# A change to a kernel

A Trainium2 kernel in raw Bass. Each change is traced through the code before it is run; then its result is given, and at the end why.

## The inputs

From the reference program:

~~~python
kernel_name = 'mk_perceiver_d1_seqx_r8_d3f6a2'
~~~

The reference program's inputs, by name, type and shape:

~~~text
x: float32 [1, 128, 512]
ctx_4096: float32 [1, 2048, 512]
mask_BxSxS2_ff0: float32 [1, 128, 2048]
L0_xattn_wq: float32 [512, 4096]
L0_xattn_wk: float32 [512, 1024]
L0_xattn_wv: float32 [512, 1024]
L0_xattn_wo: float32 [4096, 512]
L0_attn_in_proj_w: float32 [18560, 512]
L0_attn_conv_w: float32 [10240, 1, 4]
L0_attn_conv_b: float32 [10240]
L0_attn_dt_bias: float32 [128]
L0_attn_A_log: float32 [128]
L0_attn_D: float32 [128]
L0_attn_norm_weight: float32 [8192]
L0_attn_out_proj_w: float32 [512, 8192]
L0_ffn_weight_quantized: int32 [131072]
L0_ffn_weight_scales: float32 [512, 32]
L0_ffn_weight_zero_points: int32 [512, 32]
L0_ffn_bias: float32 [512]
~~~

## The kernel

This version passes the check below. Parts that the changes do not touch are left out, as marked.

~~~python
from contextlib import ExitStack
import numpy as np
import concourse.bass as bass
from concourse import mybir
F32 = mybir.dt.float32
F32R = mybir.dt.float32r
I32 = mybir.dt.int32
ALU = mybir.AluOpType
ACT = mybir.ActivationFunctionType
X_AXIS = mybir.AxisListType.X
P = 128
DM = 512
KC = DM // P
SK = 2048
KB = SK // 512
KT = SK // P
G = 8
HG = 4
DH = 128
# ... lines 20 to 30 left out
PAIRS = (slice(0, KC // 2), slice(KC // 2, KC))
# ... lines 32 to 37 stand in the diff
    if not isinstance(count, int) or count > 0:
# ... lines 39 to 41 left out
def build(nc, x, mask, ctx_t, rope_k_cos, rope_k_sin, rope_q_cos, rope_q_sin, wk, wv, wq, wo, w_dt, w_bc,
          w_hs, w_gate, w_out, conv_w, conv_b, dt_bias, a_log, d_skip, norm_w, q_packed, q_scale, q_zero,
          q_bias, out):
    with ExitStack() as whole:
        def sb(name, shape, dt=F32, scope=whole):
            return scope.enter_context(nc.sbuf_tensor(name, shape, dt))
# ... lines 48 to 55 left out
        ident = sb("ident", [P, P])
        ones = sb("ones", [P, P])
        upper = sb("upper", [P, P])
        ones_r = sb("ones_r", [P, P], F32R)
# ... lines 60 to 64 left out
        attn = ExitStack()
        ctx_hi = sb("ctx_hi", [P, KC, SK], F32R, attn)
# ... lines 67 to 72 stand in the diff
        sin_k = sb("sin_k", [P, SK], F32, attn)
        mask_sb = sb("mask_sb", [P, SK], F32, attn)
        pt_hi_01 = sb("pt_hi_01", [P, 2, 512], F32R, attn)
        pt_lo_01 = sb("pt_lo_01", [P, 2, 512], F32R, attn)
        third = ExitStack()
        sb("rope_a_first", [P, 512], F32, third)
        pt_hi_2 = sb("pt_hi_2", [P, 512], F32R, third)
# ... lines 80 to 102 stand in the diff
        cos_q = sb("cos_q", [P, DH // 2], F32, attn)
        sin_q = sb("sin_q", [P, DH // 2], F32, attn)
        block_max = sb("block_max", [P, HG, KB], F32, attn)
        neg_max = sb("neg_max", [P, HG], F32, attn)
        row_sum = sb("row_sum", [P, HG], F32, attn)
        inv_hi = sb("inv_hi", [P, HG], F32R, attn)
# ... lines 109 to 114 stand in the diff
        attn_lo = sb("attn_lo", [P, HG, P], F32R, output)
# ... lines 116 to 122 stand in the diff
        mam = ExitStack()
        arriving = ExitStack()
# ... lines 125 to 173 left out
        bank = [whole.enter_context(nc.psum_tensor(f"bank{i}", [P, 512], F32)) for i in range(8)]
        ring_a = bank[0:4]
        ring_b = bank[4:6]
        pv_bank, oq_bank = bank[6], bank[7]
        inv_sum, inv_lo = oq_bank[:, 0:HG], oq_bank[:, HG:2 * HG]
        dt_bank = bank[1]
# ... lines 180 to 197 stand in the diff
            bc_act_ready aT_mm step_decay_ready decay_rows_stored decay_in0 decay_in1 same_step_ready scan_ready g_mm gm_ready
# ... lines 199 to 203 left out
        s = {n: whole.enter_context(nc.semaphore(n)) for n in names}
# ... lines 205 to 210 stand in the diff
        @block.sync
        def _(sp):
            sp.dma_start(xres[:, :], x).then_inc(s["x_in"], 16)
            sp.dma_start(wk_raw[:, :, :], wk[0]).then_inc(s["wk_in"], 16)
            def load_context(b):
                sp.dma_start(ctx_raw[:, b, :, :], ctx_t[:, :, b * 512:(b + 1) * 512]).then_inc(ctx_in[b], 16)
            def load_rope_k(b):
                blk = slice(b * 512, (b + 1) * 512)
                sp.dma_start(cos_k[:, blk], rope_k_cos[:, blk]).then_inc(rope_k_in[b], 16)
# ... lines 220 to 260 stand in the diff
            sp.dma_start(w_dt_sb[:, :, :], w_dt).then_inc(s["dt_in"], 16)
# ... lines 262 to 307 left out
        def _(pe):
            def pairs(dst, left_hi, left_lo, right_hi, right_lo, first, last):
                pe.matmul(dst, left_hi, right_hi, start=first, stop=False)
                pe.matmul(dst, left_hi, right_lo, start=False, stop=False)
                return pe.matmul(dst, left_lo, right_hi, start=False, stop=last)
# ... lines 313 to 317 left out
            def first_head(g):
                return isinstance(g, int) and g == 0
            def project_k_block(g, b):
                if b == 0:
                    pe.wait_ge(s["wk_lo_ready"], g + 1)
                if not first_head(g):
                    pe.wait_ge(s["scores_masked"], HG * KB * g - KB + b + 1)
                for c in range(KC):
                    if first_head(g):
                        pe.wait_ge(s["ctx_lo_ready"], 2 * b + c // 2 + 1 if b < 2 else b + 3)
                    last = pairs(ring_a[b][:, :], wk_hi[:, c, :], wk_lo[:, c, :],
                                 ctx_hi[:, c, b * 512:(b + 1) * 512], ctx_lo[:, c, b * 512:(b + 1) * 512],
                                 c == 0, c == KC - 1)
                last.then_inc(s["kproj_ready"], 1)
# ... lines 332 to 400 stand in the diff
                    pe.wait_ge(s["last_exp"], t // 4 + 1)
# ... lines 402 to 404 left out
                last.then_inc(s["pT_mm"], 1)
            def attend(g, last_head):
                for t in range(KT + 2):
# ... lines 408 to 426 stand in the diff
                        last = pairs(pv_bank[:, :], v_hi[:, j, :], v_lo[:, j, :], pt_hi[j % 3], pt_lo[j % 3],
                                     j == 0, j == KT - 1)
                last.then_inc(s["pv_ready"], 1)
            def project_out(g):
                pe.wait_ge(s["wo_lo_ready"], g + 1)
                pe.wait_ge(s["attn_lo_ready"], g + 1)
                for h in range(HG):
                    last = pairs(oq_bank[:, :], attn_hi[:, h, :], attn_lo[:, h, :], wqo_hi[:, h, :], wqo_lo[:, h, :],
                                 h == 0, h == HG - 1)
# ... lines 436 to 464 stand in the diff
                for h in range(HG):
                    pe.wait_ge(s["attn_lo_ready"], G + h // 2)
# ... lines 467 to 590 left out
        def _(act):
# ... lines 592 to 600 stand in the diff
                    .then_inc(s["attn_hi_ready"], 1)
            def q_high(g):
                act.wait_ge(s["qT_mm"], g + 1)
                act.activation(qT_hi[:, :, :].rearrange("p h t -> p (h t)"), ring_b[0][:, :], ACT.Copy)\
# ... lines 605 to 642 stand in the diff
                        continue
                    act.activation(probs[:, h, :], probs[:, h, :], ACT.Exp, bias=neg_max[:, h:h + 1],
# ... lines 645 to 652 stand in the diff
                    act.activation(pt_hi[t % 3], ring_b[(t + 1) % 2][:, :], ACT.Copy).then_inc(s["pt_hi_ready"], 1)
# ... lines 654 to 661 stand in the diff
            act.wait_ge(first_ctx_in[0], 16)
            ctx_high(0, PAIRS[0])
            act.wait_ge(s["xnT_mm"], 1)
            act.activation(qx_hi[:, :, :].rearrange("p c t -> p (c t)"), oq_bank[:, :], ACT.Copy)\
# ... lines 666 to 699 stand in the diff
                act.wait_ge(s["attn_out_ready"], G + i)
                act.activation(attn_hi[:, 2 * i:2 * i + 2, :].rearrange("p h t -> p (h t)"),
                               probs[:, 1, 256 * i:256 * (i + 1)], ACT.Copy).then_inc(s["attn_hi_ready"], 1)
# ... lines 703 to 803 left out
        def _(dve):
            def half_stats(n, half):
                if n > 1:
                    dve.wait_ge(s["xres_half_added"], 2 * (n - 2) + half + 1)
                dve.bn_stats(stats[:, half, :], xres[:, HALVES[half]]).then_inc(s["norm_stats"], 1)
            def layer_norm(n):
                dve.wait_ge(s["norm_stats"], 2 * n)
                dve.bn_aggr(mean_var[:, :], stats[:, :, :].rearrange("p a b -> p (a b)")).then_inc(s["norm_agg"], 1)
# ... lines 812 to 870 stand in the diff
                        keep_wait_apart(dve)
                        dve.tensor_tensor_reduce(
                            out=probs[:, h, b * 512:(b + 1) * 512], in0=ring_a[b][:, :],
                            in1=mask_sb[:, b * 512:(b + 1) * 512], scale=1.0, scalar=LOWEST, op0=ALU.add, op1=ALU.max,
# ... lines 875 to 883 stand in the diff
                    dve.wait_ge(s["last_exp"], KB)
                    dve.tensor_reduce(row_sum[:, HG - 1:HG], block_max[:, HG - 1, :], X_AXIS, ALU.add)\
# ... lines 886 to 889 left out
                dve.tensor_scalar(inv_hi[:, :], inv_sum, 1.0, None, ALU.mult).then_inc(s["inv_hi_ready"], 1)
# ... lines 891 to 898 stand in the diff
                dve.wait_ge(s["pT_mm"], KT * g + 1)
                dve.tensor_tensor(diag_lo, ident[:, :].unsqueeze(1).broadcast_to([P, HG, P]),
                                  inv_lo.unsqueeze(2).broadcast_to([P, HG, P]), ALU.mult)\
                    .then_inc(s["diag_ready"], 1)
            def pt_low(g, last_head):
                for t in range(KT):
                    dve.wait_ge(s["pt_hi_ready"], KT * g + t + 1)
                    dve.tensor_tensor(pt_lo[t % 3], ring_b[(t + 1) % 2][:, :], pt_hi[t % 3].bitcast(F32), ALU.subtract)\
                        .then_inc(s["pt_lo_ready"], 1)
                    if t == sum_steps(last_head)[0]:
# ... lines 909 to 914 stand in the diff
                dve.tensor_tensor(probs[:, 1, 0:512], pv_bank[:, :], probs[:, 2, 0:512], ALU.mult)\
                    .then_inc(s["attn_out_ready"], 1)
            def add_out(g):
                dve.wait_ge(s["oproj_ready"], g + 1)
# ... lines 919 to 929 left out
            def ctx_low(b, i, pieces=slice(0, KC)):
                dve.wait_ge(s["ctx_hi_ready"], i)
                dve.tensor_tensor(ctx_lo[:, pieces, b * 512:(b + 1) * 512], ctx_raw[:, b, pieces, :],
                                  ctx_hi[:, pieces, b * 512:(b + 1) * 512].bitcast(F32), ALU.subtract)\
                    .then_inc(s["ctx_lo_ready"], 1)
            def first_k_rotate(b):
                dve.wait_ge(rope_k_in[b], 32)
                k_rotate(0, b)
            ctx_low(0, 1, PAIRS[0])
            dve.wait_ge(s["qx_hi_ready"], 1)
            dve.tensor_tensor(qx_lo[:, :, :].rearrange("p c t -> p (c t)"), oq_bank[:, :],
# ... lines 941 to 974 stand in the diff
            for i in range(2):
                two = slice(256 * i, 256 * (i + 1))
                dve.tensor_tensor(probs[:, 1, two], pv_bank[:, two], probs[:, 2, two], ALU.mult)\
                    .then_inc(s["attn_out_ready"], 1)
            for i in range(2):
                two = slice(2 * i, 2 * i + 2)
# ... lines 981 to 1050 left out
            def scan_decay(n, i):
                dve.wait_ge(decay_in[i], 16 * n + 16)
                for j in range(2):
                    heads = decay[:, i, 4 * j:4 * j + 4, :].rearrange("p h l -> p (h l)")
                    dve.tensor_tensor_scan(heads, heads, same_step_bank[:, :], 0.0, ALU.mult, ALU.max)\
                        .then_inc(s["scan_ready"], 1)
            def decay_products(n, i):
                for j in range(2):
                    heads = decay[:, i, 4 * j:4 * j + 4, :].rearrange("p h l -> p (h l)")
# ... lines 1060 to 1070 left out
            def scale_weights():
                dve.wait_ge(s["digits_off"], KC)
                for o in range(KC):
                    last = dve.tensor_tensor(weights[:, o, :].rearrange("p (g k) -> p g k", g=QG),
# ... lines 1075 to 1162 left out
        def _(pool):
# ... lines 1164 to 1168 left out
            def split_weight(raw, hi, lo, arrived, hi_done, lo_done, g):
                pool.wait_ge(arrived, 16 * (g + 1))
                keep_wait_apart(pool)
                pool.tensor_copy(hi[:, :, :], raw[:, :, :]).then_inc(hi_done, 1)
# ... lines 1173 to 1189 stand in the diff
                    .then_inc(done, 1)
            pool.memset(half_neg[:, :], -0.5).then_inc(s["consts_ready"], 1)
            pool.memset(ones[:, :], 1.0).then_inc(s["consts_ready"], 1)
            pool.wait_ge(s["consts_ready"], 2)
            pool.tensor_copy(ones_r[:, :], ones[:, :]).then_inc(s["ones_r_ready"], 1)
            pool.affine_select(out=ident[:, :], in_=ones[:, :], compare_op=ALU.is_equal, fill=0.0, base=0,
                               pattern=[[-1, P]], channel_multiplier=1).then_inc(s["consts_ready"], 1)
            pool.affine_select(out=upper[:, :], in_=ones[:, :], compare_op=ALU.is_ge, fill=0.0, base=0,
# ... lines 1198 to 1212 stand in the diff
                pool.tensor_tensor(w_out_lo[:, i, :, :], w_out_sb[:, i, :, :], w_out_hi[:, i, :, :].bitcast(F32),
                                   ALU.subtract).then_inc(s["wout_lo_ready"], 1)
# ... lines 1215 to 1247 left out
def _rope_tables():
    freq = _F(1.0) / _F(10000.0) ** (np.arange(0, DH, 2, dtype=_F) / _F(DH))
    angle = np.arange(SK, dtype=_F)[:, None] * freq[None, :].astype(_F)
    cos, sin = np.cos(angle.astype(np.float64)), np.sin(angle.astype(np.float64))
# ... lines 1252 to 1298 left out
~~~

## The check

Each version is built for the chip and then run in the instruction-level simulator with its race detector on. The run must end, and the outputs must be finite and agree with the reference within bounds. A version can fail by a data race, a semaphore race, a deadlock, NaN or inf, wrong values, a read of memory that it has not written, or a refusal by the build. The simulator fills memory that was never written with NaN and refuses most reads of bytes that still belong to an earlier tile. The race detector takes semaphore waits and drains, with what follows from them, as order. Queue order serves between TensorE's matmuls and transposes, except in the row-tile case below; on another engine it does not order a compute instruction's write after an earlier compute instruction's read, whatever the distance. It also counts as data races, when nothing orders them, two engines on one PSUM bank and 32-partition quadrant, reads included; two matmuls from different row tiles of one tiling mode into one bank and quadrant; and two Pool instructions in which different Q7 cores both read or both write the same 16 partitions, the cores being counted from each operand's start partition. A wait on an engine's compute instruction covers its earlier compute instructions. Most reads of SBUF or PSUM bytes last written under another tensor's name are refused, padding included.

## Change 1, to the kernel above

~~~diff
--- before.py
+++ after.py
@@ -32,6 +32,9 @@
 HALVES = (slice(0, DM // 2), slice(DM // 2, DM))
 EPS = 1e-5
 LOWEST = -3.4028234663852886e38
+ROPE_STEPS = (3, 5, 7, 9)
+def rope_slot(b):
+    return 1 if b == 0 else 0
 def sum_steps(last_head):
     return (11, 12, 14, 15) if last_head else (1, 4, 7, 8)
 def at_least(eng, sem, count):
@@ -67,6 +70,13 @@
         ctx_lo = sb("ctx_lo", [P, KC, SK], F32R, attn)
         k_hi = sb("k_hi", [P, SK], F32R, attn)
         k_lo = sb("k_lo", [P, SK], F32R, attn)
+        first_half = ExitStack()
+        wva_hi = sb("wva_hi", [P, KC, HG * DH], F32R, first_half)
+        arriving = ExitStack()
+        wva_raw = sb("wva_raw", [P, KC, HG * DH], F32, arriving)
+        arriving.close()
+        wva_lo = sb("wva_lo", [P, KC, HG * DH], F32R, first_half)
+        first_half.close()
         v_hi = sb("v_hi", [P, KT, DH], F32R, attn)
         v_lo = sb("v_lo", [P, KT, DH], F32R, attn)
         cos_k = sb("cos_k", [P, SK], F32, attn)
@@ -80,23 +90,17 @@
         sb("rope_b_first", [P, 512], F32, third)
         pt_lo_2 = sb("pt_lo_2", [P, 512], F32R, third)
         third.close()
-        diagonal = ExitStack()
-        diag_hi = sb("diag_hi", [P, HG, P], F32R, diagonal)
-        diagonal.close()
         rope_a = sb("rope_a", [P, 2, 512], F32, attn)
         rope_b = sb("rope_b", [P, 2, 512], F32, attn)
         pt_hi = [pt_hi_01[:, 0, :], pt_hi_01[:, 1, :], pt_hi_2[:, :]]
         pt_lo = [pt_lo_01[:, 0, :], pt_lo_01[:, 1, :], pt_lo_2[:, :]]
         wqo_hi = sb("wqo_hi", [P, KC, 512], F32R, attn)
         wk_hi = sb("wk_hi", [P, KC, DH], F32R, attn)
-        wv_hi = sb("wv_hi", [P, KC, DH], F32R, attn)
         arriving = ExitStack()
         wk_raw = sb("wk_raw", [P, KC, DH], F32, arriving)
-        wv_raw = sb("wv_raw", [P, KC, DH], F32, arriving)
         wqo_raw = sb("wqo_raw", [P, KC, 512], F32, arriving)
         arriving.close()
         wk_lo = sb("wk_lo", [P, KC, DH], F32R, attn)
-        wv_lo = sb("wv_lo", [P, KC, DH], F32R, attn)
         wqo_lo = sb("wqo_lo", [P, KC, 512], F32R, attn)
         qT_hi = sb("qT_hi", [P, HG, P], F32R, attn)
         qT_lo = sb("qT_lo", [P, HG, P], F32R, attn)
@@ -109,6 +113,13 @@
         stage = ExitStack()
         ctx_raw = sb("ctx_raw", [P, KB, KC, 512], F32, stage)
         stage.close()
+        second_half = ExitStack()
+        wvb_hi = sb("wvb_hi", [P, KC, HG * DH], F32R, second_half)
+        arriving = ExitStack()
+        wvb_raw = sb("wvb_raw", [P, KC, HG * DH], F32, arriving)
+        arriving.close()
+        wvb_lo = sb("wvb_lo", [P, KC, HG * DH], F32R, second_half)
+        second_half.close()
         output = ExitStack()
         sb("probs_of_three", [P, HG - 1, SK], F32, output)
         attn_hi = sb("attn_hi", [P, HG, P], F32R, output)
@@ -116,7 +127,7 @@
         output.close()
         turned = ExitStack()
         probs_r = sb("probs_r", [P, HG, SK], F32R, turned)
-        diag_lo = probs_r[:, :, 0:P]
+        diag_lo, diag_hi = probs_r[:, :, 0:P], probs_r[:, :, P:2 * P]
         turned.close()
         probs = sb("probs", [P, HG, SK], F32, attn)
         attn.close()
@@ -180,18 +191,20 @@
         bc_bank = [bank[0], bank[2], bank[3], bank[4]]
         last_step_bank = bank[1][:, MH:MH + P]
         same_step_bank = bank[7]
+        v_bank = [bank[5], bank[6]]
+        v_store = [nc.dram_tensor(f"v_{part}", (G // HG, KT, P, HG * DH), F32).ap() for part in ("high", "low")]
         decay_rows = nc.dram_tensor("decay_rows", (CH, HC * P), F32).ap()
         gm_bank = [bank[1], bank[5]]
         def ygT_bank(t, last_chunk):
             return bank[3] if last_chunk and t >= 2 else bank[4]
         def hs_bank(n, i):
             return bank[6] if isinstance(n, int) and n == 0 and i == 1 else bank[0]
-        names = """consts_ready ones_r_ready x_in mask_in tables_in bias_in wk_in wv_in
+        names = """consts_ready ones_r_ready x_in mask_in tables_in bias_in wk_in wva_in wvb_in v_in v_out0 v_out1
             wq_in wo_in out_stored xres_half_added norm_stats norm_agg norm_eps norm_rstd xn_ready xnT_mm xnT_ready
-            qx_hi_ready qx_lo_ready first_wq_hi first_wq_lo wq_hi_ready wq_lo_ready wo_hi_ready wo_lo_ready
-            attn_hi_ready attn_lo_ready ctx_hi_ready ctx_lo_ready wk_hi_ready wk_lo_ready wv_hi_ready wv_lo_ready
+            qx_hi_ready qx_lo_ready wq_hi_ready wq_lo_ready wo_hi_ready wo_lo_ready
+            attn_hi_ready attn_lo_ready ctx_hi_ready ctx_lo_ready wk_hi_ready wk_lo_ready wva_hi_ready wva_lo_ready wvb_hi_ready wvb_lo_ready
             kproj_ready krope_mul krope_add k_hi_ready k_lo_ready qproj_ready qrope_mul qrope_add qT_mm qT_hi_ready
-            qT_lo_ready vproj_ready v_copied vT_mm v_hi_ready v_lo_ready scores_ready scores_masked neg_max_ready
+            qT_lo_ready v_mm v_hi_ready v_lo_ready scores_ready scores_masked neg_max_ready
             probs_ready pT_mm pt_hi_ready pt_lo_ready pv_ready inv_sum_ready inv_hi_ready inv_lo_ready diag_ready
             bcast_mm bcast_ready attn_out_ready oproj_ready res_added small_in dequant_in dt_in gate_in0 gate_in1
             hs_in0 hs_in1 wout_in0 wout_in1 dt_mm dt_step dt_act neg_a a_dt_ready bc_mm bc_tap bc_tap_added bc_conv
@@ -205,6 +218,7 @@
         first_ctx_in = [whole.enter_context(nc.semaphore(f"first_ctx_in{i}")) for i in range(2)]
         ctx_in = [whole.enter_context(nc.semaphore(f"ctx_in{b}")) for b in range(KB)]
         rope_k_in = [whole.enter_context(nc.semaphore(f"rope_k_in{b}")) for b in range(KB)]
+        v_out = [s["v_out0"], s["v_out1"]]
         gate_in, hs_in, wout_in, decay_in = ([s[f"{n}{i}"] for i in range(2)]
                                              for n in ("gate_in", "hs_in", "wout_in", "decay_in"))
         block = whole.enter_context(nc.Block())
@@ -220,41 +234,60 @@
                 sp.dma_start(sin_k[:, blk], rope_k_sin[:, blk]).then_inc(rope_k_in[b], 16)
             for i, two in enumerate(PAIRS):
                 sp.dma_start(ctx_raw[:, 0, two, :], ctx_t[:, two, 0:512]).then_inc(first_ctx_in[i], 16)
-            sp.dma_start(wqo_raw[:, :, :], wq[0]).then_inc(s["wq_in"], 16)
+            for h in range(HG):
+                sp.dma_start(wva_raw[:, :, h * DH:(h + 1) * DH], wv[h]).then_inc(s["wva_in"], 16)
             load_context(1)
-            sp.dma_start(cos_q[:, :], rope_q_cos).then_inc(s["tables_in"], 16)
-            sp.dma_start(sin_q[:, :], rope_q_sin).then_inc(s["tables_in"], 16)
             load_rope_k(0)
-            sp.dma_start(wv_raw[:, :, :], wv[0]).then_inc(s["wv_in"], 16)
             load_context(2)
             load_rope_k(1)
             load_context(3)
+            sp.dma_start(wqo_raw[:, :, :], wq[0]).then_inc(s["wq_in"], 16)
+            sp.dma_start(cos_q[:, :], rope_q_cos).then_inc(s["tables_in"], 16)
+            sp.dma_start(sin_q[:, :], rope_q_sin).then_inc(s["tables_in"], 16)
             load_rope_k(2)
             load_rope_k(3)
             sp.dma_start(mask_sb[:, :], mask).then_inc(s["mask_in"], 16)
+            sp.wait_ge(s["ctx_lo_ready"], 4)
+            for h in range(HG):
+                sp.dma_start(wvb_raw[:, :, h * DH:(h + 1) * DH], wv[HG + h]).then_inc(s["wvb_in"], 16)
+            def store_v(tile):
+                half, t = tile // KT, tile % KT
+                sp.wait_ge(s["v_lo_ready"], tile + 1)
+                for store, part in zip(v_store, (pt_hi, pt_lo)):
+                    sp.dma_start(store[half, t, :, :], part[tile % 2].bitcast(F32)).then_inc(v_out[tile % 2], 16)
+            def load_v(half, h):
+                for store, part in zip(v_store, (v_hi, v_lo)):
+                    sp.dma_start(part[:, :, :].bitcast(F32), store[half, :, :, h * DH:(h + 1) * DH].rearrange("t p d -> p t d"))\
+                        .then_inc(s["v_in"], 16)
+            for tile in range(KT):
+                store_v(tile)
+            sp.wait_ge(s["kproj_ready"], KB)
+            sp.dma_start(wk_raw[:, :, :], wk[1]).then_inc(s["wk_in"], 16)
+            for slot in range(2):
+                sp.wait_ge(v_out[slot], 32 * KT // 2)
+            load_v(0, 0)
+            for tile in range(KT, 2 * KT):
+                store_v(tile)
             sp.wait_ge(s["qproj_ready"], 1)
             sp.dma_start(wqo_raw[:, :, :], wq[1]).then_inc(s["wq_in"], 16)
-            sp.wait_ge(s["kproj_ready"], KB)
-            sp.dma_start(wk_raw[:, :, :], wk[1]).then_inc(s["wk_in"], 16)
-            sp.wait_ge(s["vproj_ready"], KB)
-            sp.dma_start(wv_raw[:, :, :], wv[1]).then_inc(s["wv_in"], 16)
-            with sp.Fori(2, G) as g:
-                sp.wait_ge(s["qproj_ready"], g)
-                sp.dma_start(wqo_raw[:, :, :], wo[g - 2]).then_inc(s["wo_in"], 16)
-                sp.wait_ge(s["kproj_ready"], KB * g)
-                sp.dma_start(wk_raw[:, :, :], wk[g]).then_inc(s["wk_in"], 16)
-                sp.wait_ge(s["vproj_ready"], KB * g)
-                sp.dma_start(wv_raw[:, :, :], wv[g]).then_inc(s["wv_in"], 16)
-                sp.wait_ge(s["oproj_ready"], g - 1)
-                sp.dma_start(wqo_raw[:, :, :], wq[g]).then_inc(s["wq_in"], 16)
-            sp.wait_ge(s["qproj_ready"], G)
-            sp.dma_start(wqo_raw[:, :, :], wo[G - 2]).then_inc(s["wo_in"], 16)
-            sp.wait_ge(s["oproj_ready"], G - 1)
+            for slot in range(2):
+                sp.wait_ge(v_out[slot], 32 * KT)
+            for g in range(G - 1):
+                sp.wait_ge(s["qproj_ready"], g + 2)
+                sp.dma_start(wqo_raw[:, :, :], wo[g]).then_inc(s["wo_in"], 16)
+                if g + 2 < G:
+                    sp.wait_ge(s["kproj_ready"], KB * (g + 2))
+                    sp.dma_start(wk_raw[:, :, :], wk[g + 2]).then_inc(s["wk_in"], 16)
+                sp.wait_ge(s["pv_ready"], g + 1)
+                load_v((g + 1) // HG, (g + 1) % HG)
+                sp.wait_ge(s["oproj_ready"], g + 1)
+                if g + 2 < G:
+                    sp.dma_start(wqo_raw[:, :, :], wq[g + 2]).then_inc(s["wq_in"], 16)
             sp.dma_start(wqo_raw[:, :, :], wo[G - 1]).then_inc(s["wo_in"], 16)
             def load_decay(c, slot):
                 sp.dma_start(decay[:, slot, :, :].rearrange("p h l -> p (h l)"),
                              decay_rows[c, :].partition_broadcast(P)).then_inc(decay_in[slot], 16)
-            sp.wait_ge(s["vproj_ready"], KB * G)
+            sp.wait_ge(s["kproj_ready"], KB * G)
             for i in range(BCC):
                 ring, sem = (w_gate_sb, gate_in) if i < 2 else (w_out_sb, wout_in)
                 sp.dma_start(ring[:, i % 2, :, :], w_bc[i]).then_inc(sem[i % 2], 16)
@@ -332,69 +365,48 @@
             def project_q(g):
                 if first_head(g):
                     pe.wait_ge(s["qx_lo_ready"], 1)
+                pe.wait_ge(s["wq_lo_ready"], g + 1)
                 for c in range(KC):
-                    if first_head(g) and c == 0:
-                        pe.wait_ge(s["first_wq_lo"], 1)
-                    elif c == (2 if first_head(g) else 0):
-                        pe.wait_ge(s["wq_lo_ready"], g + 1)
                     last = pairs(oq_bank[:, :], qx_hi[:, c, :], qx_lo[:, c, :], wqo_hi[:, c, :], wqo_lo[:, c, :],
                                  c == 0, c == KC - 1)
                 last.then_inc(s["qproj_ready"], 1)
             def transpose_q(g):
                 pe.wait_ge(s["qrope_add"], g + 1)
                 if not first_head(g):
-                    pe.wait_ge(s["v_lo_ready"], KB * g - 1)
+                    pe.wait_ge(s["pt_lo_ready"], KT * (g - 1))
                 for h in range(HG):
-                    last = pe.transpose(ring_b[0][:, h * P:(h + 1) * P], rope_a[:, 0, h * P:(h + 1) * P], ident[:, :])
+                    last = pe.transpose(ring_b[0][:, h * P:(h + 1) * P], rope_a[:, 1, h * P:(h + 1) * P], ident[:, :])
                 last.then_inc(s["qT_mm"], 1)
-            def project_qk_and_first_v(g):
-                project_k_block(g, 0)
-                project_q(g)
-                project_k_block(g, 1)
-                transpose_q(g)
-                project_k_block(g, 2)
-                project_k_block(g, 3)
-                project_v_block(g, 0)
-            def project_v_block(g, b):
-                if b == 0:
-                    pe.wait_ge(s["wv_lo_ready"], g + 1)
-                pe.wait_ge(s["krope_mul"], KB * g + b + 1)
+            def project_v(tile):
+                t = tile % KT
+                if tile < KT:
+                    right_hi, right_lo = wva_hi, wva_lo
+                else:
+                    right_hi, right_lo = wvb_hi, wvb_lo
+                    pe.wait_ge(s["wvb_lo_ready"], 1)
+                if tile >= 2:
+                    pe.wait_ge(s["v_lo_ready"], tile - 1)
                 for c in range(KC):
-                    last = pairs(ring_a[b][:, :], wv_hi[:, c, :], wv_lo[:, c, :],
-                                 ctx_hi[:, c, b * 512:(b + 1) * 512], ctx_lo[:, c, b * 512:(b + 1) * 512],
-                                 c == 0, c == KC - 1)
-                last.then_inc(s["vproj_ready"], 1)
-            def transpose_v_block(g, b):
-                pe.wait_ge(s["v_copied"], KB * g + b + 1)
-                if b == 0:
-                    if first_head(g):
-                        pe.wait_ge(s["qT_lo_ready"], 1)
-                    else:
-                        pe.wait_ge(s["pt_lo_ready"], KT * g)
-                if b >= 2:
-                    pe.wait_ge(s["v_lo_ready"], KB * g + b - 1)
-                for t in range(4):
-                    last = pe.transpose(ring_b[b % 2][:, t * P:(t + 1) * P], rope_b[:, b % 2, t * P:(t + 1) * P],
-                                        ident[:, :])
-                last.then_inc(s["vT_mm"], 1)
-            def scores(g):
+                    if tile == 0:
+                        pe.wait_ge(s["wva_lo_ready"], c // 2 + 1)
+                    keys = slice(t * P, (t + 1) * P)
+                    last = pairs(v_bank[tile % 2][:, :], ctx_hi[:, c, keys], ctx_lo[:, c, keys], right_hi[:, c, :],
+                                 right_lo[:, c, :], c == 0, c == KC - 1)
+                last.then_inc(s["v_mm"], 1)
+            def scores(g, heads):
                 pe.wait_ge(s["qT_lo_ready"], g + 1)
-                for h in range(HG):
+                for h in heads:
                     for b in range(KB):
                         j = KB * h + b
                         if h == 0:
                             pe.wait_ge(s["k_lo_ready"], KB * g + b + 1)
-                            pe.wait_ge(s["v_copied"], KB * g + b + 1)
                         else:
                             pe.wait_ge(s["scores_masked"], HG * KB * g + j - KB + 1)
                         pairs(ring_a[b][:, :], qT_hi[:, h, :], qT_lo[:, h, :], k_hi[:, b * 512:(b + 1) * 512],
                               k_lo[:, b * 512:(b + 1) * 512], True, True).then_inc(s["scores_ready"], 1)
-                    if h == 0:
-                        transpose_v_block(g, KB - 1)
             def transpose_probs(g, t, last_head):
                 if t == 0:
                     pe.wait_ge(s["probs_ready"], HG * (g + 1) - last_head)
-                    pe.wait_ge(s["v_lo_ready"], KB * (g + 1))
                 elif t >= 2:
                     pe.wait_ge(s["pt_lo_ready"], KT * g + t - 1)
                 if last_head and t % 4 == 0:
@@ -408,19 +420,19 @@
                     if t == 1 and not last_head:
                         pe.wait_ge(s["qT_lo_ready"], g + 2)
                     if t == 2 and not last_head:
-                        project_v_block(g + 1, 1)
+                        project_k_block(g + 1, KB - 1)
+                    if t == 2:
+                        pe.wait_ge(s["v_in"], 32 * (g + 1))
                     if t < KT:
                         transpose_probs(g, t, last_head)
                     if t == sum_steps(last_head)[2]:
                         if first_head(g) or not isinstance(g, int):
                             pe.wait_ge(s["ones_r_ready"], 1)
                         pe.wait_ge(s["diag_ready"], g + 1)
-                        pe.matmul(oq_bank[:, :].rearrange("p (h t) -> p h t", h=HG), ones_r[:, :], diag_hi[:, :, :],
+                        pe.matmul(oq_bank[:, :].rearrange("p (h t) -> p h t", h=HG), ones_r[:, :], diag_hi,
                                   start=True, stop=False)
                         pe.matmul(oq_bank[:, :].rearrange("p (h t) -> p h t", h=HG), ones_r[:, :], diag_lo,
                                   start=False, stop=True).then_inc(s["bcast_mm"], 1)
-                    if t == KT + 1 and not last_head:
-                        project_v_block(g + 1, 2)
                     if t >= 2:
                         j = t - 2
                         pe.wait_ge(s["pt_lo_ready"], KT * g + j + 1)
@@ -436,29 +448,28 @@
                 last.then_inc(s["oproj_ready"], 1)
             pe.wait_ge(s["consts_ready"], 4)
             transpose_norm(1)
-            project_k_block(0, 0)
-            project_q(0)
-            project_k_block(0, 1)
-            transpose_q(0)
-            project_v_block(0, 0)
-            project_k_block(0, 2)
-            project_v_block(0, 1)
-            project_k_block(0, 3)
-            project_v_block(0, 2)
-            project_v_block(0, 3)
-            transpose_v_block(0, 0)
-            transpose_v_block(0, 1)
-            transpose_v_block(0, 2)
+            for b in range(KB):
+                project_k_block(0, b)
+                for t in range(4):
+                    project_v(4 * b + t)
+            for t in range(KT):
+                if t == KT // 2:
+                    project_q(0)
+                if t == 3 * KT // 4:
+                    transpose_q(0)
+                project_v(KT + t)
+            scores(0, range(1))
             with pe.Fori(0, G - 1) as g:
-                scores(g)
-                project_qk_and_first_v(g + 1)
+                scores(g, range(1, HG))
+                project_k_block(g + 1, 0)
+                project_k_block(g + 1, 1)
+                project_q(g + 1)
+                project_k_block(g + 1, 2)
+                transpose_q(g + 1)
                 attend(g, False)
-                transpose_v_block(g + 1, 0)
-                project_v_block(g + 1, 3)
-                transpose_v_block(g + 1, 1)
+                scores(g + 1, range(1))
                 project_out(g)
-                transpose_v_block(g + 1, 2)
-            scores(G - 1)
+            scores(G - 1, range(1, HG))
             attend(G - 1, True)
             pe.wait_ge(s["wo_lo_ready"], G)
             for dst, cols in zip((oq_bank, bank[0]), HALVES):
@@ -592,9 +603,6 @@
             def wq_high(g):
                 act.wait_ge(s["wq_in"], 16 * (g + 1))
                 act.activation(wqo_hi[:, :, :], wqo_raw[:, :, :], ACT.Copy).then_inc(s["wq_hi_ready"], 1)
-            def wo_high(g):
-                act.wait_ge(s["wo_in"], 16 * (g + 1))
-                act.activation(wqo_hi[:, :, :], wqo_raw[:, :, :], ACT.Copy).then_inc(s["wo_hi_ready"], 1)
             def attn_high(g):
                 act.wait_ge(s["attn_out_ready"], g + 1)
                 act.activation(attn_hi[:, :, :].rearrange("p h t -> p (h t)"), probs[:, 1, 0:512], ACT.Copy)\
@@ -605,38 +613,21 @@
                     .then_inc(s["qT_hi_ready"], 1)
             def k_high(g, b):
                 act.wait_ge(s["krope_add"], KB * g + b + 1)
-                act.activation(k_hi[:, b * 512:(b + 1) * 512], rope_a[:, (b + 1) % 2, :], ACT.Copy)\
+                act.activation(k_hi[:, b * 512:(b + 1) * 512], rope_a[:, rope_slot(b), :], ACT.Copy)\
                     .then_inc(s["k_hi_ready"], 1)
-            def q_and_k_high(g):
-                k_high(g, 0)
-                q_high(g)
-                k_high(g, 1)
-                wo_high(g - 1)
-                k_high(g, 2)
-                k_high(g, 3)
-            def v_copy(g, b):
-                act.wait_ge(s["vproj_ready"], KB * g + max(b, 2 * (b % 2)) + 1)
-                act.wait_ge(s["krope_add"], KB * g + KB)
-                if b >= 2:
-                    act.wait_ge(s["vT_mm"], KB * g + b - 1)
-                act.activation(rope_b[:, b % 2, :], ring_a[b][:, :], ACT.Copy).then_inc(s["v_copied"], 1)
-            def v_high(g, b):
-                act.wait_ge(s["vT_mm"], KB * g + b + 1)
-                act.activation(v_hi[:, 4 * b:4 * b + 4, :].rearrange("p t d -> p (t d)"), ring_b[b % 2][:, :],
-                               ACT.Copy).then_inc(s["v_hi_ready"], 1)
-            def v_rest(g):
-                for b in range(KB - 1):
-                    v_high(g, b)
-                    if b == 0 and not (isinstance(g, int) and g == 0):
-                        attn_high(g - 1)
-                    if b + 2 < KB:
-                        v_copy(g, b + 2)
+            def v_high(tile):
+                act.wait_ge(s["v_mm"], tile + 1)
+                if tile >= 2:
+                    act.wait_ge(v_out[tile % 2], 32 * (tile // 2))
+                act.activation(pt_hi[tile % 2], v_bank[tile % 2][:, :], ACT.Copy).then_inc(s["v_hi_ready"], 1)
             def last_exp_block(b):
                 h, blk = HG - 1, slice(b * 512, (b + 1) * 512)
                 act.activation(probs[:, h, blk], probs[:, h, blk], ACT.Exp, bias=neg_max[:, h:h + 1],
                                accum_out=block_max[:, h, b:b + 1]).then_inc(s["last_exp"], 1)
             def exps(g, last_head):
                 for h in range(HG):
+                    if h == 1 and not last_head:
+                        wq_high(g + 1)
                     act.wait_ge(s["neg_max_ready"], HG * g + h + 1)
                     if last_head and h == HG - 1:
                         last_exp_block(0)
@@ -645,8 +636,8 @@
                                    accum_out=row_sum[:, h:h + 1]).then_inc(s["probs_ready"], 1)
             def pt_high(g, last_head):
                 for t in range(KT):
-                    if t == 2:
-                        act.wait_ge(s["k_lo_ready"], KB * (g + (1 if last_head else 2)))
+                    if t == 2 and not last_head:
+                        act.wait_ge(s["qT_mm"], g + 2)
                     if last_head and t % 4 == 2 and t // 4 < KB - 1:
                         last_exp_block(t // 4 + 1)
                     act.wait_ge(s["pT_mm"], KT * g + t + 1)
@@ -654,8 +645,8 @@
                     if t == sum_steps(last_head)[3]:
                         act.wait_ge(s["bcast_mm"], g + 1)
                         act.activation(probs[:, 2, 0:512], oq_bank[:, :], ACT.Copy).then_inc(s["bcast_ready"], 1)
-                if not last_head:
-                    v_copy(g + 1, 1)
+                    if t == 11 and not last_head:
+                        k_high(g + 1, KB - 1)
             def ctx_high(b, pieces=slice(0, KC)):
                 act.activation(ctx_hi[:, pieces, b * 512:(b + 1) * 512], ctx_raw[:, b, pieces, :], ACT.Copy)\
                     .then_inc(s["ctx_hi_ready"], 1)
@@ -666,34 +657,47 @@
                 .then_inc(s["qx_hi_ready"], 1)
             act.wait_ge(first_ctx_in[1], 16)
             ctx_high(0, PAIRS[1])
-            act.wait_ge(s["wq_in"], 16)
-            for two, done in zip(PAIRS, (s["first_wq_hi"], s["wq_hi_ready"])):
-                act.activation(wqo_hi[:, two, :], wqo_raw[:, two, :], ACT.Copy).then_inc(done, 1)
+            act.wait_ge(s["wva_in"], 64)
+            for two in PAIRS:
+                act.activation(wva_hi[:, two, :], wva_raw[:, two, :], ACT.Copy).then_inc(s["wva_hi_ready"], 1)
             act.wait_ge(ctx_in[1], 16)
             ctx_high(1, PAIRS[0])
             ctx_high(1, PAIRS[1])
+            v_high(0)
             act.wait_ge(ctx_in[2], 16)
             ctx_high(2)
+            v_high(1)
             k_high(0, 0)
-            q_high(0)
             act.wait_ge(ctx_in[3], 16)
             ctx_high(3)
+            v_high(2)
+            v_high(3)
+            wq_high(0)
+            v_high(4)
             k_high(0, 1)
+            v_high(5)
+            act.wait_ge(s["wvb_in"], 64)
+            act.activation(wvb_hi[:, :, :], wvb_raw[:, :, :], ACT.Copy).then_inc(s["wvb_hi_ready"], 1)
+            v_high(6)
+            v_high(7)
+            v_high(8)
             k_high(0, 2)
+            for tile in range(9, 13):
+                v_high(tile)
             k_high(0, 3)
-            v_copy(0, 0)
-            v_copy(0, 1)
-            v_rest(0)
+            for tile in range(13, KT + 3 * KT // 4):
+                v_high(tile)
+            q_high(0)
+            for tile in range(KT + 3 * KT // 4, 2 * KT):
+                v_high(tile)
             with act.Fori(0, G - 1) as g:
-                v_high(g, KB - 1)
-                wq_high(g + 1)
                 exps(g, False)
-                q_and_k_high(g + 1)
-                v_copy(g + 1, 0)
+                k_high(g + 1, 0)
+                k_high(g + 1, 1)
+                q_high(g + 1)
+                k_high(g + 1, 2)
                 pt_high(g, False)
-                v_rest(g + 1)
-            v_high(G - 1, KB - 1)
-            wo_high(G - 1)
+                attn_high(g)
             exps(G - 1, True)
             pt_high(G - 1, True)
             for i in range(2):
@@ -812,59 +816,59 @@
                 dve.wait_ge(s["norm_rstd"], n)
                 dve.tensor_scalar(xn[:, :], xres[:, :], mean_var[:, 0:1], rstd[:, 0:1], ALU.subtract, ALU.mult)\
                     .then_inc(s["xn_ready"], 1)
+            def k_rotate_step(g, b, step):
+                blk, slot = slice(b * 512, (b + 1) * 512), rope_slot(b)
+                if step == 0:
+                    dve.wait_ge(s["kproj_ready"], KB * g + b + 1)
+                    if b == 0 and not (isinstance(g, int) and g == 0):
+                        dve.wait_ge(s["pv_ready"], g - 1)
+                    if b == 1 and not (isinstance(g, int) and g == 0):
+                        dve.wait_ge(s["k_lo_ready"], KB * g)
+                    if b >= 2:
+                        dve.wait_ge(s["k_lo_ready"], KB * g + b)
+                    dve.tensor_tensor(rope_b[0:64, slot, :], ring_a[b][64:128, :], sin_k[64:128, blk], ALU.mult)
+                elif step == 1:
+                    dve.tensor_tensor(rope_b[64:128, slot, :], ring_a[b][0:64, :], sin_k[0:64, blk], ALU.mult)
+                elif step == 2:
+                    dve.tensor_tensor(ring_a[b][:, :], ring_a[b][:, :], cos_k[:, blk], ALU.mult)\
+                        .then_inc(s["krope_mul"], 1)
+                else:
+                    dve.wait_ge(s["krope_mul"], KB * g + b + 1)
+                    dve.tensor_tensor(rope_a[:, slot, :], ring_a[b][:, :], rope_b[:, slot, :], ALU.add)\
+                        .then_inc(s["krope_add"], 1)
             def k_rotate(g, b):
-                blk, slot = slice(b * 512, (b + 1) * 512), (b + 1) % 2
-                dve.wait_ge(s["kproj_ready"], KB * g + b + 1)
-                if b == 0 and not (isinstance(g, int) and g == 0):
-                    dve.wait_ge(s["k_lo_ready"], KB * g)
-                    dve.wait_ge(s["vT_mm"], KB * g)
-                if b == 1:
-                    dve.wait_ge(s["qT_mm"], g + 1)
-                if b >= 2:
-                    dve.wait_ge(s["k_lo_ready"], KB * g + b - 1)
-                dve.tensor_tensor(rope_a[:, slot, :], ring_a[b][:, :], cos_k[:, blk], ALU.mult)
-                dve.tensor_tensor(rope_b[0:64, slot, :], ring_a[b][64:128, :], sin_k[64:128, blk], ALU.mult)
-                dve.tensor_tensor(rope_b[64:128, slot, :], ring_a[b][0:64, :], sin_k[0:64, blk], ALU.mult)\
-                    .then_inc(s["krope_mul"], 1)
-                dve.wait_ge(s["krope_mul"], KB * g + b + 1)
-                dve.tensor_tensor(rope_a[:, slot, :], rope_a[:, slot, :], rope_b[:, slot, :], ALU.add)\
-                    .then_inc(s["krope_add"], 1)
+                for step in range(4):
+                    k_rotate_step(g, b, step)
             def q_rotate(g):
                 dve.wait_ge(s["qproj_ready"], g + 1)
+                dve.wait_ge(s["k_lo_ready"], KB * g + 1)
                 q = oq_bank[:, :].rearrange("p (h two d) -> p h two d", h=HG, two=2)
-                qb = rope_b[:, 0, :].rearrange("p (h two d) -> p h two d", h=HG, two=2)
+                qb = rope_b[:, 1, :].rearrange("p (h two d) -> p h two d", h=HG, two=2)
                 cos = cos_q[:, :].unsqueeze(1).broadcast_to([P, 2 * HG, DH // 2])
                 sin = sin_q[:, :].unsqueeze(1).broadcast_to([P, HG, DH // 2])
-                dve.tensor_tensor(rope_a[:, 0, :].rearrange("p (h d) -> p h d", d=DH // 2),
-                                  oq_bank[:, :].rearrange("p (h d) -> p h d", d=DH // 2), cos, ALU.mult)
                 dve.scalar_tensor_tensor(qb[:, :, 0, :], q[:, :, 1, :], -1.0, sin, ALU.mult, ALU.mult)
-                dve.tensor_tensor(qb[:, :, 1, :], q[:, :, 0, :], sin, ALU.mult).then_inc(s["qrope_mul"], 1)
+                dve.tensor_tensor(qb[:, :, 1, :], q[:, :, 0, :], sin, ALU.mult)
+                dve.tensor_tensor(oq_bank[:, :].rearrange("p (h d) -> p h d", d=DH // 2),
+                                  oq_bank[:, :].rearrange("p (h d) -> p h d", d=DH // 2), cos, ALU.mult)\
+                    .then_inc(s["qrope_mul"], 1)
                 dve.wait_ge(s["qrope_mul"], g + 1)
-                dve.tensor_tensor(rope_a[:, 0, :], rope_a[:, 0, :], rope_b[:, 0, :], ALU.add)\
+                dve.tensor_tensor(rope_a[:, 1, :], oq_bank[:, :], rope_b[:, 1, :], ALU.add)\
                     .then_inc(s["qrope_add"], 1)
             def q_low(g):
                 dve.wait_ge(s["qT_hi_ready"], g + 1)
                 dve.tensor_tensor(qT_lo[:, :, :].rearrange("p h t -> p (h t)"), ring_b[0][:, :],
                                   qT_hi[:, :, :].rearrange("p h t -> p (h t)").bitcast(F32), ALU.subtract)\
                     .then_inc(s["qT_lo_ready"], 1)
-            def q_and_k(g):
-                k_rotate(g, 0)
-                q_rotate(g)
-                k_rotate(g, 1)
-                q_low(g)
-                k_rotate(g, 2)
-                k_rotate(g, 3)
-            def v_low(g, b):
-                dve.wait_ge(s["v_hi_ready"], KB * g + b + 1)
-                dve.tensor_tensor(v_lo[:, 4 * b:4 * b + 4, :].rearrange("p t d -> p (t d)"), ring_b[b % 2][:, :],
-                                  v_hi[:, 4 * b:4 * b + 4, :].rearrange("p t d -> p (t d)").bitcast(F32),
-                                  ALU.subtract).then_inc(s["v_lo_ready"], 1)
+            def v_low(tile):
+                dve.wait_ge(s["v_hi_ready"], tile + 1)
+                dve.tensor_tensor(pt_lo[tile % 2], v_bank[tile % 2][:, :], pt_hi[tile % 2].bitcast(F32), ALU.subtract)\
+                    .then_inc(s["v_lo_ready"], 1)
             def row_max(g, h):
                 dve.wait_ge(s["scores_masked"], HG * KB * g + KB * (h + 1))
                 dve.tensor_reduce(neg_max[:, h:h + 1], block_max[:, h, :], X_AXIS, ALU.max, negate=True)\
                     .then_inc(s["neg_max_ready"], 1)
-            def mask_scores(g):
-                for h in range(HG):
+            def mask_scores(g, heads):
+                for h in heads:
                     for b in range(KB):
                         dve.wait_ge(s["mask_in"], 16)
                         dve.wait_ge(s["scores_ready"], HG * KB * g + KB * h + b + 1)
@@ -875,9 +879,8 @@
                             accum_out=block_max[:, h, b:b + 1]).then_inc(s["scores_masked"], 1)
                         if b == 0 and h > 0:
                             row_max(g, h - 1)
-                    if h == 0:
-                        v_low(g, KB - 1)
-                row_max(g, HG - 1)
+                if HG - 1 in heads:
+                    row_max(g, HG - 1)
             def inverse_sums(g, last_head):
                 dve.wait_ge(s["probs_ready"], HG * (g + 1) - last_head)
                 if last_head:
@@ -891,8 +894,8 @@
                 dve.wait_ge(s["inv_hi_ready"], g + 1)
                 dve.tensor_tensor(inv_lo, inv_sum, inv_hi[:, :].bitcast(F32), ALU.subtract)\
                     .then_inc(s["inv_lo_ready"], 1)
-                dve.wait_ge(s["k_lo_ready"], KB * (g + (1 if last_head else 2)))
-                dve.tensor_tensor(diag_hi[:, :, :], ident[:, :].unsqueeze(1).broadcast_to([P, HG, P]),
+                dve.wait_ge(s["pT_mm"], KT * g + 2)
+                dve.tensor_tensor(diag_hi, ident[:, :].unsqueeze(1).broadcast_to([P, HG, P]),
                                   inv_sum.unsqueeze(2).broadcast_to([P, HG, P]), ALU.mult)
             def inverse_sums_low(g):
                 dve.wait_ge(s["inv_lo_ready"], g + 1)
@@ -909,6 +912,8 @@
                         inverse_sums(g, last_head)
                     if t == sum_steps(last_head)[1]:
                         inverse_sums_low(g)
+                    if not last_head and t in ROPE_STEPS:
+                        k_rotate_step(g + 1, KB - 1, ROPE_STEPS.index(t))
             def scale_out(g):
                 dve.wait_ge(s["bcast_ready"], g + 1)
                 dve.wait_ge(s["pv_ready"], g + 1)
@@ -941,34 +946,51 @@
                               qx_hi[:, :, :].rearrange("p c t -> p (c t)").bitcast(F32), ALU.subtract)\
                 .then_inc(s["qx_lo_ready"], 1)
             ctx_low(0, 2, PAIRS[1])
-            for two, high, low in zip(PAIRS, ("first_wq_hi", "wq_hi_ready"), ("first_wq_lo", "wq_lo_ready")):
-                dve.wait_ge(s[high], 1)
-                dve.tensor_tensor(wqo_lo[:, two, :], wqo_raw[:, two, :], wqo_hi[:, two, :].bitcast(F32), ALU.subtract)\
-                    .then_inc(s[low], 1)
+            for i, two in enumerate(PAIRS):
+                dve.wait_ge(s["wva_hi_ready"], i + 1)
+                dve.tensor_tensor(wva_lo[:, two, :], wva_raw[:, two, :], wva_hi[:, two, :].bitcast(F32), ALU.subtract)\
+                    .then_inc(s["wva_lo_ready"], 1)
             ctx_low(1, 3, PAIRS[0])
+            v_low(0)
             ctx_low(1, 4, PAIRS[1])
+            v_low(1)
             first_k_rotate(0)
+            v_low(2)
+            ctx_low(2, 5)
+            v_low(3)
+            v_low(4)
+            first_k_rotate(1)
+            v_low(5)
+            ctx_low(3, 6)
+            for tile in range(6, 9):
+                v_low(tile)
+            first_k_rotate(2)
+            for tile in range(9, 13):
+                v_low(tile)
+            first_k_rotate(3)
+            for tile in range(13, KT + KT // 2):
+                v_low(tile)
             dve.wait_ge(s["tables_in"], 32)
             q_rotate(0)
-            ctx_low(2, 5)
-            first_k_rotate(1)
+            for tile in range(KT + KT // 2, KT + 3 * KT // 4):
+                v_low(tile)
             q_low(0)
-            ctx_low(3, 6)
-            first_k_rotate(2)
-            first_k_rotate(3)
-            for b in range(KB - 1):
-                v_low(0, b)
+            for tile in range(KT + 3 * KT // 4, 2 * KT):
+                v_low(tile)
+            mask_scores(0, range(1))
             with dve.Fori(0, G - 1) as g:
-                mask_scores(g)
-                q_and_k(g + 1)
+                mask_scores(g, range(1, HG))
+                k_rotate(g + 1, 0)
+                k_rotate(g + 1, 1)
+                q_rotate(g + 1)
+                k_rotate(g + 1, 2)
+                q_low(g + 1)
                 pt_low(g, False)
                 scale_out(g)
-                v_low(g + 1, 0)
                 attn_low(g)
-                v_low(g + 1, 1)
+                mask_scores(g + 1, range(1))
                 add_out(g)
-                v_low(g + 1, 2)
-            mask_scores(G - 1)
+            mask_scores(G - 1, range(1, HG))
             pt_low(G - 1, True)
             dve.wait_ge(s["bcast_ready"], G)
             dve.wait_ge(s["pv_ready"], G)
@@ -1173,17 +1195,17 @@
                 pool.wait_ge(hi_done, g + 1)
                 pool.tensor_tensor(lo[:, :, :], raw[:, :, :], hi[:, :, :].bitcast(F32), ALU.subtract)\
                     .then_inc(lo_done, 1)
-            def k_low(g):
-                for b in range(KB):
+            def k_low(g, blocks):
+                for b in blocks:
                     blk = slice(b * 512, (b + 1) * 512)
                     pool.wait_ge(s["k_hi_ready"], KB * g + b + 1)
-                    pool.tensor_tensor(k_lo[:, blk], rope_a[:, (b + 1) % 2, :], k_hi[:, blk].bitcast(F32),
+                    pool.tensor_tensor(k_lo[:, blk], rope_a[:, rope_slot(b), :], k_hi[:, blk].bitcast(F32),
                                        ALU.subtract)\
                         .then_inc(s["k_lo_ready"], 1)
             def split_wk(g):
                 split_weight(wk_raw, wk_hi, wk_lo, s["wk_in"], s["wk_hi_ready"], s["wk_lo_ready"], g)
-            def split_wv(g):
-                split_weight(wv_raw, wv_hi, wv_lo, s["wv_in"], s["wv_hi_ready"], s["wv_lo_ready"], g)
+            def split_wo(g):
+                split_weight(wqo_raw, wqo_hi, wqo_lo, s["wo_in"], s["wo_hi_ready"], s["wo_lo_ready"], g)
             def wqo_low(hi_ready, done, g):
                 pool.wait_ge(hi_ready, g + 1)
                 pool.tensor_tensor(wqo_lo[:, :, :], wqo_raw[:, :, :], wqo_hi[:, :, :].bitcast(F32), ALU.subtract)\
@@ -1198,15 +1220,24 @@
                                pattern=[[1, P]], channel_multiplier=-1).then_inc(s["consts_ready"], 1)
             norm_scale(1)
             split_wk(0)
-            split_wv(0)
-            k_low(0)
+            k_low(0, range(1))
+            for c in range(KC):
+                pool.wait_ge(s["wq_hi_ready"], 1)
+                last = pool.tensor_tensor(wqo_lo[:, c, :], wqo_raw[:, c, :], wqo_hi[:, c, :].bitcast(F32), ALU.subtract)
+            last.then_inc(s["wq_lo_ready"], 1)
+            k_low(0, range(1, 2))
+            for c in range(KC):
+                pool.wait_ge(s["wvb_hi_ready"], 1)
+                last = pool.tensor_tensor(wvb_lo[:, c, :], wvb_raw[:, c, :], wvb_hi[:, c, :].bitcast(F32), ALU.subtract)
+            last.then_inc(s["wvb_lo_ready"], 1)
+            k_low(0, range(2, KB))
             with pool.Fori(1, G) as g:
                 split_wk(g)
                 wqo_low(s["wq_hi_ready"], s["wq_lo_ready"], g)
-                split_wv(g)
-                k_low(g)
-                wqo_low(s["wo_hi_ready"], s["wo_lo_ready"], g - 1)
-            wqo_low(s["wo_hi_ready"], s["wo_lo_ready"], G - 1)
+                k_low(g, range(KB - 1))
+                split_wo(g - 1)
+                k_low(g, range(KB - 1, KB))
+            split_wo(G - 1)
             norm_scale(2)
             def out_low(n, i):
                 pool.wait_ge(s["wout_hi_ready"], 2 * n + i + 1)
~~~

### Trace

1. Hunks in order.
- Constants: `ROPE_STEPS`, `rope_slot` (block 0 uses slot 1, the others slot 0).
- SBUF: `wva_hi/raw/lo` lie where `v_hi/v_lo` follow; `wvb_*` over `ctx_raw`/`probs`; `diag_hi` moves into `probs_r`; `wv_*` go.
- PSUM and DRAM: `v_bank` = banks 5 and 6; `v_store` in DRAM; new semaphores `wva_in`, `wvb_in`, `v_in`, `v_out0/1`, `v_mm`.
- SP: new load order; `store_v` from `pt_hi/pt_lo`, `load_v` into `v_hi/v_lo`; a Python loop over heads.
- PE: `project_v(tile)`, scores split by head, block 3 of K inside `attend`.
- ACT: `v_high(tile)`, `wq_high` in `exps`, `k_high` of block 3 at t = 11.
- DVE: K rotation in four steps, now with an in-place PSUM multiply; the same for `q_rotate`; `v_low(tile)`.
- Pool: `split_wo`, `k_low` by blocks, chunked `wqo_lo` and `wvb_lo`.

2. First-half weight overlay. `wva_raw` is [128, 4, 512] fp32, 8 KiB per partition. `wva_lo` takes the closed `wva_raw` bytes, so the subtraction is element over element, and it waits on `wva_hi_ready`. `v_hi` and `v_lo`, 8 KiB each, then cover `wva_hi` and `wva_lo`. Could `load_v(0, 0)` overwrite weights in use? SP waits `v_out[slot] >= 32 * KT // 2` = 256 on each slot. Eight tiles per slot, two DMAs of 16 each, make exactly 256. Every such store follows `v_lo_ready`, which follows the matmuls. That load is ordered.

3. Second-half overlay. The `wvb_*` tensors occupy 16 KiB from the start of `ctx_raw`, which is blocks 0 and 1 at 8 KiB each. The load waits `ctx_lo_ready >= 4`, the two pieces of each of those blocks. `probs` writes over them come only after `scores(0, range(1))`, behind all 32 projected tiles on PE. This overlay is ordered.

4. Start-up circularity. PE runs K0, V0–3, K1, V4–7, and so on. ACT reaches `v_high(0)` after `ctx_high(1)`, then `ctx_high(2)`, `v_high(1)`, `k_high(0, 0)`. DVE runs `v_low(0)`, `ctx_low` to count 4, `v_low(1)`, `first_k_rotate(0)`. K1 needs counts 3 and 4, while V2 needs `v_lo_ready >= 1` and V3 needs 2. Each producer sits ahead of its consumer, and the same holds for K2 (count 5) after `v_low(2)` and for K3 (count 6) after `v_low(5)`. No cycle appears.

5. V banks. Tile 2 waits `v_lo_ready >= 1`, so bank 5 is free of both readers, because `v_low(0)` itself waited for `v_high(0)`. Tile 31 waits 30, the same distance. Banks 5 and 6 belong to PE and then to ACT and DVE in turn.

6. K rotation, step by step, block 0 of head 0. Step 0 executes
`dve.tensor_tensor(rope_b[0:64, slot, :], ring_a[b][64:128, :], ...)`, a read of bank 0, partitions 64–127. Step 1 reads partitions 0–63 of bank 0. Neither increments a semaphore. Step 2 executes
`dve.tensor_tensor(ring_a[b][:, :], ring_a[b][:, :], cos_k[:, blk], ALU.mult)`, a write of all 128 partitions of bank 0. The removed code put this product into `rope_a`, so `ring_a` was only read.

7. Is anything between the reads of steps 0 and 1 and the write of step 2? `k_rotate` is `for step in range(4): k_rotate_step(g, b, step)`. The only waits are at the top of step 0 and at the top of step 3 (`krope_mul`). Step 2 starts with no wait and no drain. The wait on `krope_mul` in step 3 orders the later addition, not the write that raises it. VectorE queue order does not count for a write after an earlier read, so the write of bank 0 is unordered with two earlier reads of it. The Trainium skill's VectorE page likewise warns that the per-instruction DRAIN is a start gap and not a visibility fence. This is met on the first `first_k_rotate(0)`, on every schedule.

8. Does the interleaved form close it? In `pt_low`, steps 0, 1 and 2 follow t = 3, 5 and 7. `pt_low` at t = 7 waits for `pt_hi_ready` of t = 7. That comes from the transpose of t = 7, which waited `pt_lo_ready >= KT * g + 6`, so `pt_low` is known complete through t = 5. This covers step 0, issued after t = 3, but not step 1, issued after t = 5. The interleaved block 3 is therefore also unordered between step 1 and step 2.

9. `q_rotate` has the same shape. `scalar_tensor_tensor` reads `q[:, :, 1, :]`, the next instruction reads `q[:, :, 0, :]`, and the third writes `oq_bank[:, :]`; the `qrope_mul` wait comes only after it.

10. Reuse of the rope slots. Block 1 of head g waits `k_lo_ready >= KB * g`, block 2 waits KB·g + 2, block 3 waits KB·g + 3; these cover the Pool readers of `rope_a[0]`. Block 0 waits `pv_ready >= g - 1`, behind `transpose_q(g - 1)` on PE; for g = 1 the order comes from `q_low(0)`, which follows `qT_mm`. These hold.

11. Stores of the last V tiles against the first `pt_high`. ACT's last waits on `v_out` are `32 * (30 // 2)` and `32 * (31 // 2)` = 480, which cover tiles through 29. Tiles 30 and 31 are still being read by DMA from `pt_hi[0]` and `pt_hi[1]`. SP waits 512 only after issuing `wq[1]`, and what it issues next is `wo[0]`, used by Pool's `split_wo(0)`. The wait for `v_in` at t = 2 counts `load_v(0, 0)`, issued before those stores. No printed wait reaches `pt_high(0)` at t = 0, which overwrites `pt_hi[0]`. DMA completion is not FIFO per issuing engine by the Trainium skill's DMA page, so `wq_in` does not cover it. This is a second unordered pair, later in the run.

12. Weight ring. `wo[g]` waits `qproj_ready >= g + 2`; `wq[g + 2]` waits `oproj_ready >= g + 1`. `split_wo(g - 1)` stands after `wqo_low` of head g on Pool, and its load waits on that head's Q projection. This order is consistent and makes no cycle.

13. Weighing. Space, start-up order and overlays show no earlier stop. The first fault is step 2 of the first K rotation overwriting `ring_a[0]` while the two preceding VectorE reads are unordered with it; `q_rotate` and the last V stores follow. The arithmetic may well come out right, so a data race report is the expected failure.

Verdict before the run: it fails with a data race (chance of passing: 9 in 100).

### Result

The version failed with a data race.

~~~text
RaceCondition: Single-core race (core 0)
WRITE(bank0) without proper synchronization with prior op READ(bank0) which is DVE instruction #14, but this WRITE is only synchronized with DVE instructions through #9.
Prior Instruction I-2810 : DVE TensorTensor wait:S[kproj_ready]>=1 out=[dt.float32@rope_b_set+512:[[1024, 64], [1, 512]]] in=[dt.float32@bank0_set+32768:[[512, 64], [1, 512]], dt.float32@sin_k_set+131072:[[2048, 64], [1, 512]]] op=AluOpType.mult 
Current Instruction I-2812 : DVE TensorTensor out=[dt.float32@bank0_set:[[512, 128], [1, 512]]] in=[dt.float32@bank0_set:[[512, 128], [1, 512]], dt.float32@cos_k_set:[[2048, 128], [1, 512]]] op=AluOpType.mult  update:S[krope_mul]++1
~~~

## Trying a fix

Step 7 found it: I-2810 is step 0's read of `bank0`, DVE #14; I-2812 is step 2's write, ordered only through #9. Steps 8 and 9 name its other places. A counted wait before each in-place product is needed; step 11's store race needs an earlier SP wait.

~~~diff
--- before.py
+++ after.py
@@ -269,8 +269,8 @@
             for tile in range(KT, 2 * KT):
                 store_v(tile)
+            for slot in range(2):
+                sp.wait_ge(v_out[slot], 32 * KT)
             sp.wait_ge(s["qproj_ready"], 1)
             sp.dma_start(wqo_raw[:, :, :], wq[1]).then_inc(s["wq_in"], 16)
-            for slot in range(2):
-                sp.wait_ge(v_out[slot], 32 * KT)
             for g in range(G - 1):
                 sp.wait_ge(s["qproj_ready"], g + 2)
@@ -829,10 +829,12 @@
                     dve.tensor_tensor(rope_b[0:64, slot, :], ring_a[b][64:128, :], sin_k[64:128, blk], ALU.mult)
                 elif step == 1:
-                    dve.tensor_tensor(rope_b[64:128, slot, :], ring_a[b][0:64, :], sin_k[0:64, blk], ALU.mult)
+                    dve.tensor_tensor(rope_b[64:128, slot, :], ring_a[b][0:64, :], sin_k[0:64, blk], ALU.mult)\
+                        .then_inc(s["krope_mul"], 1)
                 elif step == 2:
+                    dve.wait_ge(s["krope_mul"], 2 * (KB * g + b) + 1)
                     dve.tensor_tensor(ring_a[b][:, :], ring_a[b][:, :], cos_k[:, blk], ALU.mult)\
                         .then_inc(s["krope_mul"], 1)
                 else:
-                    dve.wait_ge(s["krope_mul"], KB * g + b + 1)
+                    dve.wait_ge(s["krope_mul"], 2 * (KB * g + b) + 2)
                     dve.tensor_tensor(rope_a[:, slot, :], ring_a[b][:, :], rope_b[:, slot, :], ALU.add)\
                         .then_inc(s["krope_add"], 1)
@@ -848,9 +850,10 @@
                 sin = sin_q[:, :].unsqueeze(1).broadcast_to([P, HG, DH // 2])
                 dve.scalar_tensor_tensor(qb[:, :, 0, :], q[:, :, 1, :], -1.0, sin, ALU.mult, ALU.mult)
-                dve.tensor_tensor(qb[:, :, 1, :], q[:, :, 0, :], sin, ALU.mult)
+                dve.tensor_tensor(qb[:, :, 1, :], q[:, :, 0, :], sin, ALU.mult).then_inc(s["qrope_mul"], 1)
+                dve.wait_ge(s["qrope_mul"], 2 * g + 1)
                 dve.tensor_tensor(oq_bank[:, :].rearrange("p (h d) -> p h d", d=DH // 2),
                                   oq_bank[:, :].rearrange("p (h d) -> p h d", d=DH // 2), cos, ALU.mult)\
                     .then_inc(s["qrope_mul"], 1)
-                dve.wait_ge(s["qrope_mul"], g + 1)
+                dve.wait_ge(s["qrope_mul"], 2 * g + 2)
                 dve.tensor_tensor(rope_a[:, 1, :], oq_bank[:, :], rope_b[:, 1, :], ALU.add)\
                     .then_inc(s["qrope_add"], 1)
~~~

Each rotation now raises its semaphore twice, and the odd count stands between the reads and the in-place write. `wq[1]` now follows both `v_out` waits, so `wq_high(1)`, which needs `wq_in` at 32, puts `pt_high(0)` behind the last stores. No cycle appears, since those stores need nothing from `wq[1]`. The counts assume no other waiter on `krope_mul` or `qrope_mul` in left-out lines; a further race hidden by the first remains possible. Chance of passing: 77 in 100.

The patched version passed the check.

The pass confirms that a counted wait before each in-place product satisfies the check; the patched version was not run on a chip. The forecast's guess that left-out lines hold no other waiter on either count did no harm. The try's "step 11's store race needs an earlier SP wait" is not borne out: where these DMAs use the same 16 engines, ring order already puts those reads before the later load's writes. That hunk, untested alone, then adds surplus order and gives up the `wq[1]` load's overlap with the last stores.

## Why change 1 failed

The deciding rule is the check's: outside TensorE, queue order does not order a compute instruction's write after an earlier compute instruction's read. Before the change the cosine product went to `rope_a`, so the rotation only read `ring_a` and needed no such order. In the repair, the odd count comes from step 1, and a wait on an engine's compute instruction covers its earlier compute instructions, so both sine reads finish before the product is written.

Chip harm is unclear. The Trainium skill's VectorE page measures stale read-after-write on one engine; the pair here is a write after a read. By its "held" model, step 1 starts its PSUM input in another quadrant than step 0, so it would start only after step 0 ended; step 1 against step 2 is not settled.

The trace in hindsight. Steps 6 and 7 decided it. Step 8's count holds, but that interleaved pair was not reported, nor was step 9's; the patched version mends both.

Step 11 is false where it says "No printed wait reaches `pt_high(0)` at t = 0", "so `wq_in` does not cover it" and "a second unordered pair". ACT's `wq_high(1)` in `exps(0, False)` waits for `wq_in` >= 32 before `pt_high(0)`, and SP issues `wq[1]` after the stores of tiles 30 and 31, even without the patch. Within one ring a later packet's write comes after an earlier packet's read, and only reads of `pt_hi` and `pt_lo` are at stake. That reaches all the stores if these DMAs use the same 16 engines, likely with 128 partitions. Step 13 repeats the slip as "the last V stores follow", and the try took it over.

To carry over. When a result on any engine but TensorE is moved in place over its source, in PSUM or SBUF, check that every earlier read of that source by the same engine is covered by a wait or a drain, or by what follows from them, before the write, since this check does not accept queue order there.
